# A change to a kernel

A Trainium2 kernel in Tile for eight cores. Each change is traced through the code before it is run; then its result is given, and at the end why.

## The inputs

From the reference program:

~~~python
kernel_name = 'mk_sandwich_d1_jaxref_r4_856e08'
~~~

The reference program's inputs, by name, type and shape, before any split over the cores:

~~~text
L0_attn_hidden_states: bfloat16 [4, 1024, 512]
L0_attn_W_in: bfloat16 [512, 2048]
L0_attn_b_in: bfloat16 [2048]
L0_attn_conv_w: bfloat16 [4, 1024]
L0_attn_conv_b: bfloat16 [1024]
L0_attn_W_x: bfloat16 [1024, 160]
L0_attn_W_dt: bfloat16 [128, 1024]
L0_attn_b_dt: bfloat16 [1024]
L0_attn_W_out: bfloat16 [1024, 512]
L0_attn_b_out: bfloat16 [512]
L0_attn_a_log: bfloat16 [1024, 16]
L0_attn_d_param: bfloat16 [1024]
L0_ffn_SU_ug: bfloat16 [512]
L0_ffn_SU_dp: bfloat16 [2048]
L0_ffn_Wscale_ug: bfloat16 [4096]
L0_ffn_Wscale_dp: bfloat16 [512]
L0_ffn_W_up: bfloat16 [2048, 512]
L0_ffn_W_gate: bfloat16 [2048, 512]
L0_ffn_W_down: bfloat16 [512, 2048]
~~~

## The kernel

This version passes the check below.

~~~python
import numpy as np
import ml_dtypes
from concourse import mybir
import concourse.bass as bass
AF = mybir.ActivationFunctionType
ALU = mybir.AluOpType
BF = mybir.dt.bfloat16
F32 = mybir.dt.float32
G = [list(range(8))]
W8 = ("core_a", "core_b", "hbm")
EPS = 1e-5
def input_shard_spec():
    return {
        "L0_attn_conv_w": (None, W8),
        "L0_attn_conv_b": (W8,),
        "L0_attn_W_x": (W8, None),
        "L0_attn_W_dt": (None, W8),
        "L0_attn_b_dt": (W8,),
        "L0_attn_a_log": (W8, None),
        "L0_attn_d_param": (W8,),
        "L0_ffn_W_up": (W8, None),
        "L0_ffn_W_gate": (W8, None),
        "L0_ffn_W_down": (W8, None),
        "L0_ffn_Wscale_dp": (W8,),
    }
def _had(n):
    h = np.array([[1.0]], dtype=np.float32)
    while h.shape[0] < n:
        h = np.block([[h, h], [h, -h]])
    return h
def kernel(tc, ins, outs):
    nc = tc.nc
    out = outs[0]
    I = {k.split("_", 2)[2]: v for k, v in ins.items()}
    x = I["hidden_states"]
    consts = np.zeros((128, 320), dtype=np.float32)
    consts[:, 0:128] = np.eye(128)
    consts[:, 128:256] = _had(128)
    consts[np.arange(128), 256 + np.arange(128) % 64] = 1.0
    table = nc.inline_tensor(consts.astype(ml_dtypes.bfloat16), name="consts")
    H4 = _had(4)
    pid = nc.sync.partition_id()
    from contextlib import ExitStack
    with ExitStack() as es:
        cp = es.enter_context(tc.sbuf_pool(name="cp", bufs=1))
        wp = es.enter_context(tc.sbuf_pool(name="wp", bufs=2))
        psm = es.enter_context(tc.psum_pool(name="psm", bufs=2))
        psd = es.enter_context(tc.psum_pool(name="psd", bufs=2))
        psy = es.enter_context(tc.psum_pool(name="psy", bufs=1))
        dp = es.enter_context(tc.tile_pool(name="dp", bufs=2, space=bass.MemoryType.DRAM))
        def misc(name, dt=F32, n=512):
            return psm.tile([128, n], dt, name=name, tag="misc")
        cst = cp.tile([128, 320], BF, name="cst")
        nc.scalar.dma_start(out=cst[:], in_=table[:])
        ident, had, mask = cst[:, 0:128], cst[:, 128:256], cst[:, 256:320]
        xo = cp.tile([128, 4, 512], BF, name="xo")
        for b0, b1 in ((0, 1), (1, 4)):
            for h in range(2):
                nc.sync.dma_start(
                    out=xo[64 * h:64 * h + 64, b0:b1, :],
                    in_=x[b0:b1, bass.ds(pid * 64 + 512 * h, 64), :].rearrange("b q f -> q b f"),
                )
            if b0 == 0:
                wi = cp.tile([128, 4, 256], BF, name="wi")
                bi = cp.tile([128, 2], BF, name="bi")
                for g in range(2):
                    nc.sync.dma_start(
                        out=wi[:, :, 128 * g:128 * g + 128],
                        in_=I["W_in"][:, bass.ds(pid * 128 + 1024 * g, 128)].rearrange("(c p) d -> p c d", p=128),
                    )
                for g in range(2):
                    nc.sync.dma_start(out=bi[:, g:g + 1], in_=I["b_in"][bass.ds(pid * 128 + 1024 * g, 128)].rearrange("(p o) -> p o", o=1))
        vec = cp.tile([128, 7], BF, name="vec")
        nc.scalar.dma_start(out=vec[:, 0:4], in_=I["conv_w"][:, :].rearrange("k d -> d k"))
        for j, k in enumerate(("conv_b", "b_dt", "d_param")):
            nc.scalar.dma_start(out=vec[:, 4 + j:5 + j], in_=I[k][:].rearrange("(p o) -> p o", o=1))
        wx = cp.tile([128, 160], BF, name="wx")
        nc.scalar.dma_start(out=wx[:], in_=I["W_x"][:, :])
        wdt = cp.tile([128, 128], BF, name="wdt")
        nc.sync.dma_start(out=wdt[:], in_=I["W_dt"][:, :])
        alog = cp.tile([128, 16], BF, name="alog")
        nc.sync.dma_start(out=alog[:], in_=I["a_log"][:, :])
        wo = cp.tile([128, 8, 512], BF, name="wo")
        bo = cp.tile([1, 512], BF, name="bo")
        wuwd = wp.tile([128, 4096], BF, name="wuwd", tag="og", bufs=1)
        wu = wuwd[:, 0:2048].rearrange("p (i f) -> p i f", i=4)
        wdn = wuwd[0:64, 2048:4096]
        fv = cp.tile([128, 38], BF, name="fv")
        wsd = cp.tile([64, 1], BF, name="wsd")
        def late_loads_1():
            for g, k in enumerate(("W_up", "W_gate")):
                nc.sync.dma_start(out=wu[:, 2 * g:2 * g + 2, :], in_=I[k][:, :].rearrange("(i p) f -> p i f", p=128))
            nc.sync.dma_start(out=fv[:, 36:38], in_=I["Wscale_ug"][bass.ds(pid * 256 + 2048, 256)].rearrange("(c p) -> p c", p=128))
            nc.sync.dma_start(out=wdn, in_=I["W_down"][:, :])
            nc.sync.dma_start(out=wsd[:], in_=I["Wscale_dp"][:].rearrange("(p o) -> p o", o=1))
        def late_loads_2():
            nc.sync.dma_start(out=fv[:, 0:4], in_=I["SU_ug"][:].rearrange("(c p) -> p c", p=128))
            nc.sync.dma_start(out=fv[:, 4:20], in_=I["SU_dp"][:].rearrange("(c p) -> p c", p=128))
            nc.sync.dma_start(out=fv[:, 20:36], in_=I["Wscale_ug"][0:2048].rearrange("(c p) -> p c", p=128))
            nc.sync.dma_start(out=bo[:], in_=I["b_out"][:].rearrange("(o f) -> o f", o=1))
            for j in range(4):
                nc.sync.dma_start(out=wo[:, 2 * j:2 * j + 2, :], in_=I["W_out"][256 * j:256 * j + 256, :].rearrange("(c p) f -> p c f", p=128))
        nhalf = cp.tile([128, 4], F32, name="nhalf")
        nc.vector.memset(nhalf[:], -0.5)
        ones = cp.tile([1, 128], BF, name="ones")
        nc.vector.memset(ones[:], 1.0)
        hid = [cp.tile([128, 1027], BF, name=f"hid{i}") for i in range(2)]
        for hh in hid:
            nc.vector.memset(hh[:, 0:3], 0.0)
        pay = cp.tile([128, 256], BF, name="pay")
        nc.vector.memset(pay[:, 128:256], 0.0)
        vecf = cp.tile([128, 7], F32, name="vecf")
        diag = cp.tile([128, 5, 128], BF, name="diag")
        A = cp.tile([128, 16], F32, name="A")
        mean1 = cp.tile([128, 4], F32, name="mean1")
        nmean1 = cp.tile([128, 4], F32, name="nmean1")
        rstd1 = cp.tile([128, 4], F32, name="rstd1")
        S = {}
        W = {}
        def small(name, n=1):
            return wp.tile([128, n], F32, name=name, tag=name)
        def ln1_stats(b0, b1):
            v1 = small("v1", 4)
            for b in range(b0, b1):
                st = small("st", 6)
                mv = small("mv", 2)
                nc.vector.bn_stats(st[:], xo[:, b, :])
                nc.vector.bn_aggr(mv[:], st[:])
                nc.vector.tensor_copy(mean1[:, b:b + 1], mv[:, 0:1])
                nc.vector.tensor_scalar(v1[:, b:b + 1], mv[:, 1:2], EPS, None, ALU.add)
            nc.gpsimd.tensor_tensor(rstd1[:, b0:b1], v1[:, b0:b1], nhalf[:, b0:b1], ALU.pow)
            nc.vector.tensor_scalar(nmean1[:, b0:b1], mean1[:, b0:b1], -1.0, None, ALU.mult)
        def collective(key, outs_, sems=1):
            c = tc.collective(replica_groups=G, shared_outs=[t[:] for t in outs_], sems=sems)
            S[key] = (c, c.__enter__())
            return S[key][1]
        def close(key):
            S.pop(key)[0].__exit__(None, None, None)
        def a_norm(b):
            xn = wp.tile([128, 512], BF, name="xn", tag="xn", bufs=1)
            nc.vector.tensor_scalar(xn[:], xo[:, b, :], mean1[:, b:b + 1], rstd1[:, b:b + 1], ALU.subtract, ALU.mult)
            pt = psm.tile([128, 4, 128], BF, name="pt", tag="misc")
            for c in range(4):
                nc.tensor.transpose(pt[:, c, :], xn[:, 128 * c:128 * c + 128], ident)
            xt = wp.tile([128, 4, 128], BF, name="xt", tag="xt", bufs=1)
            nc.scalar.copy(xt[:], pt[:])
            S["xt", b] = xt
        def c1_ready(b):
            S["xg", b] = wp.tile([128, 8, 4, 128], BF, name="xg", tag="xg", bufs=1)
            collective("c1", [S["xg", b]])
        def c1_go(b):
            cc, xg = S["c1"][1], S["xg", b]
            inc = cc.remote_dma_broadcast_einops(
                xg[:].rearrange("p r c q -> p r (c q)"), S.pop(("xt", b))[:].rearrange("p c q -> p (c q)"),
                remote_sem=cc.sems[0], repeat="R p f -> S p R f")
            cc.wait_inc(cc.sems[0], inc, acquire=[xg[:]])
            close("c1")
        def a_hid(b):
            hd, xg = hid[b % 2], S["xg", b]
            for h in range(2):
                ph = misc("ph")
                for c in range(4):
                    nc.tensor.matmul(ph[:].rearrange("p (r q) -> p r q", r=8), wi[:, c, 0:128],
                                     xg[:, :, c, 64 * h:64 * h + 64], start=c == 0, stop=c == 3)
                nc.scalar.activation(hd[:, 3 + 512 * h:515 + 512 * h], ph[:], AF.Identity, bias=bi[:, 0:1])
        def a_conv(b):
            hd = hid[b % 2]
            cv = S["cv", b] = wp.tile([128, 8, 2, 64], BF, name="cv", tag="cv")
            for h in range(2):
                pc = misc("pc")
                for k in range(4):
                    nc.tensor.matmul(pc[:], diag[:, k, :], hd[:, k + 512 * h:k + 512 * h + 512], start=k == 0, stop=k == 3)
                nc.scalar.activation(cv[:, :, h, :], pc[:].rearrange("p (s q) -> p s q", s=8), AF.Silu, bias=vec[:, 4:5])
        def a_gate(b):
            xg = S.pop(("xg", b))
            sg = S["sg", b] = wp.tile([128, 1024], BF, name="sg", tag="sg")
            for h in range(2):
                pg = misc("pg")
                for c in range(4):
                    nc.tensor.matmul(pg[:].rearrange("p (r q) -> p r q", r=8), wi[:, c, 128:256],
                                     xg[:, :, c, 64 * h:64 * h + 64], start=c == 0, stop=c == 3)
                nc.scalar.activation(sg[:, 512 * h:512 * h + 512], pg[:], AF.Silu, bias=bi[:, 1:2])
        def a_xp(b):
            xp = S["xp", b] = wp.tile([128, 8, 160], BF, name="xp", tag="xp", bufs=1)
            cvr = S["cv", b][:].rearrange("p s h q -> p s (h q)")
            for s0, s1 in ((0, 3), (3, 6), (6, 8)):
                pp = misc("pp")
                for s in range(s0, s1):
                    nc.tensor.matmul(pp[:, 160 * (s - s0):160 * (s - s0) + 160], cvr[:, s, :], wx[:], start=True, stop=True)
                nc.scalar.copy(xp[:, s0:s1, :].rearrange("p s f -> p (s f)"), pp[:, 0:160 * (s1 - s0)])
        def c2_ready(b):
            S["xr", b] = wp.tile([128, 8, 160], BF, name="xr", tag="xr", bufs=1)
            collective("c2", [S["xr", b]])
        def c2_go(b):
            cc, xr = S["c2"][1], S["xr", b]
            inc = cc.remote_dma_broadcast_einops(xr[:], S.pop(("xp", b))[:], remote_sem=cc.sems[0], rearrange="R p S f -> S p R f")
            cc.wait_inc(cc.sems[0], inc, acquire=[xr[:]])
            close("c2")
        def a_red(b):
            xr = S.pop(("xr", b))
            pr = misc("pr")
            for r in range(8):
                nc.tensor.matmul(pr[:, 0:128], xr[:, r, 0:128], ident, start=r == 0, stop=r == 7)
            for r in range(8):
                nc.tensor.matmul(pr[0:16, 128:256], xr[:, r, 144:160], ident, start=r == 0, stop=r == 7)
            for r in range(8):
                nc.tensor.matmul(pr[:, 256:272], ident, xr[:, r, 128:144], start=r == 0, stop=r == 7)
            nc.scalar.copy(pay[:, 0:128], pr[:, 0:128])
            nc.scalar.copy(pay[0:16, 128:256], pr[0:16, 128:256])
            bd = S["bd", b] = wp.tile([128, 16, 64], BF, name="bd", tag="xp", bufs=1)
            nc.vector.tensor_tensor(bd[:], pr[:, 256:272, None].to_broadcast([128, 16, 64]),
                                    mask[:, None, :].to_broadcast([128, 16, 64]), ALU.mult)
        def c3_ready(b):
            S["pyg", b] = wp.tile([128, 8, 256], BF, name="pyg", tag="pyg", bufs=1)
            S["bdg", b] = [wp.tile([128, 8, 4, 64], BF, name="bdg", tag="bdg", bufs=6) for _ in range(4)]
            collective("c3", [S["pyg", b]] + S["bdg", b], sems=5)
        def c3_go(b):
            cc, pyg, bdg, bd = S["c3"][1], S["pyg", b], S["bdg", b], S.pop(("bd", b))
            i0 = cc.remote_dma_broadcast_einops(pyg[:], pay[:], remote_sem=cc.sems[0], repeat="R p f -> S p R f")
            i1 = [cc.remote_dma_broadcast_einops(
                bdg[j][:].rearrange("p r n t -> p r (n t)"), bd[:, 4 * j:4 * j + 4, :].rearrange("p n t -> p (n t)"),
                remote_sem=cc.sems[1 + j], repeat="R p f -> S p R f") for j in range(4)]
            cc.wait_inc(cc.sems[0], i0, acquire=[pyg[:]])
            for j in range(4):
                cc.wait_inc(cc.sems[1 + j], i1[j], acquire=[bdg[j][:]])
            close("c3")
        def a_cd(b):
            pyg = S["pyg", b]
            cd = S["cd", b] = dp.tile([16, 1024], BF, name="cd", tag="cd")
            for h in range(2):
                nc.sync.dma_start(
                    out=cd[:, 512 * h:512 * h + 512].rearrange("n (r q) -> n r q", r=8),
                    in_=pyg[0:16, :, 128 + 64 * h:192 + 64 * h])
        def a_cb(b, j):
            t = S["cb", b, j] = wp.tile([128, 2, 1024], BF, name="cb", tag="cb", bufs=5)
            nc.sync.dma_start(
                out=t[:].rearrange("p n t -> p (n t)"),
                in_=S["cd", b][2 * j:2 * j + 2, :].rearrange("n t -> (n t)").rearrange("(o f) -> o f", o=1).to_broadcast([128, 2048]))
        def a_delta(b):
            pyg = S["pyg", b]
            dl = S["dl", b] = wp.tile([128, 1024], F32, name="dl", tag="dl")
            for h in range(2):
                pd = misc("pd")
                nc.tensor.matmul(pd[:].rearrange("p (r q) -> p r q", r=8), wdt[:], pyg[:, :, 64 * h:64 * h + 64], start=True, stop=True)
                nc.scalar.activation(dl[:, 512 * h:512 * h + 512], pd[:], AF.Softplus, bias=vec[:, 5:6])
        def a_dx(b):
            dx = S["dx", b] = wp.tile([128, 8, 2, 64], BF, name="dx", tag="dx", bufs=1)
            nc.vector.tensor_tensor(dx[:].rearrange("p r h q -> p h r q"), S["dl", b][:].rearrange("p (h r q) -> p h r q", h=2, r=8),
                                    S["cv", b][:].rearrange("p r h q -> p h r q"), ALU.mult)
        def a_dxt(b):
            px = psm.tile([128, 8, 128], BF, name="px", tag="misc")
            dxr = S.pop(("dx", b))[:].rearrange("p r h q -> p r (h q)")
            for r in range(8):
                nc.tensor.transpose(px[:, r, :], dxr[:, r, :], ident)
            dxt = S["dxt", b] = wp.tile([128, 8, 128], BF, name="dxt", tag="dxt")
            nc.scalar.copy(dxt[:], px[:])
        def p_up_scale():
            wsg = cp.tile([128, 2], F32, name="wsg")
            nc.vector.tensor_scalar(wsg[:], fv[:, 36:38], float(512 ** -0.5), None, ALU.mult)
            for i in range(2):
                nc.vector.tensor_scalar(wu[:, 2 + i, :], wu[:, 2 + i, :], wsg[:, i:i + 1], None, ALU.mult)
        def p_up_t():
            wos = S["wos"] = wp.tile([128, 4, 2, 256], BF, name="wos", tag="act", bufs=2)
            for i in range(4):
                pw = psm.tile([128, 4, 128], BF, name="pw", tag="misc")
                for c in range(4):
                    nc.tensor.transpose(pw[:, c, :], wu[:, i, 128 * c:128 * c + 128], ident)
                nc.scalar.copy(wos[:, :, i // 2, 128 * (i % 2):128 * (i % 2) + 128], pw[:])
        def c6_ready():
            W["wug"] = cp.tile([128, 8, 4, 2, 256], BF, name="wug")
            collective("c6", [W["wug"]])
        def c6_go():
            cc, wug = S["c6"][1], W["wug"]
            inc = cc.remote_dma_broadcast_einops(
                wug[:].rearrange("p r c g i -> p r (c g i)"), S.pop("wos")[:].rearrange("p c g i -> p (c g i)"),
                remote_sem=cc.sems[0], repeat="R p f -> S p R f")
            cc.wait_inc(cc.sems[0], inc, acquire=[wug[:]])
            close("c6")
        def p_dn_scale():
            wsf = cp.tile([64, 1], F32, name="wsf")
            nc.vector.tensor_copy(wsf[:], wsd[:])
            nc.vector.tensor_scalar(wdn, wdn, wsf[:, 0:1], None, ALU.mult)
        def p_dn_t():
            pw = psm.tile([128, 16, 64], BF, name="pw2", tag="misc")
            for c in range(16):
                nc.tensor.transpose(pw[:, c, :], wdn[:, 128 * c:128 * c + 128], ident[0:64, 0:64])
            b0 = S["b0"] = wp.tile([128, 1024], F32, name="b0", tag="act", bufs=2)
            nc.scalar.copy(b0[:], pw[:].rearrange("p c o -> p (c o)"))
        def p_dn_fly(eng):
            b0 = S.pop("b0")
            b1 = wp.tile([128, 1024], F32, name="b1", tag="da", bufs=3)
            bb = S["bb"] = wp.tile([128, 1024], BF, name="bb", tag="fo", bufs=1)
            src, dst = b0, b1
            for s in range(4):
                hh = 64 << s
                d = bb if s == 3 else dst
                sv = src[:].rearrange("p (a two f) -> p a two f", two=2, f=hh)
                dv = d[:].rearrange("p (a two f) -> p a two f", two=2, f=hh)
                eng.tensor_tensor(dv[:, :, 0, :], sv[:, :, 0, :], sv[:, :, 1, :], ALU.add)
                eng.tensor_tensor(dv[:, :, 1, :], sv[:, :, 0, :], sv[:, :, 1, :], ALU.subtract)
                src, dst = d, src
        def p_dn_h():
            rsc = cp.tile([128, 16], F32, name="rsc")
            nc.vector.tensor_tensor(rsc[:], fv[:, 4:20], fv[:, 20:36], ALU.mult)
            nc.vector.tensor_scalar(rsc[:], rsc[:], float(2.0 ** -10), None, ALU.mult)
            wdo = S["wdo"] = wp.tile([128, 16, 64], BF, name="wdo", tag="x1", bufs=1)
            bb = S.pop("bb")
            for h in range(2):
                ph = misc("phd")
                nc.tensor.matmul(ph[:], had, bb[:, 512 * h:512 * h + 512], start=True, stop=True)
                nc.vector.tensor_tensor(wdo[:, 8 * h:8 * h + 8, :], ph[:].rearrange("p (c o) -> p c o", c=8),
                                        rsc[:, 8 * h:8 * h + 8, None].to_broadcast([128, 8, 64]), ALU.mult)
        def c7_ready():
            W["wdg"] = cp.tile([128, 8, 16, 64], BF, name="wdg")
            collective("c7", [W["wdg"]])
        def c7_go():
            cc, wdg = S["c7"][1], W["wdg"]
            inc = cc.remote_dma_broadcast_einops(
                wdg[:].rearrange("p r c o -> p r (c o)"), S.pop("wdo")[:].rearrange("p c o -> p (c o)"),
                remote_sem=cc.sems[0], repeat="R p f -> S p R f")
            cc.wait_inc(cc.sems[0], inc, acquire=[wdg[:]])
            close("c7")
        def p_hsu():
            suf = cp.tile([128, 8], F32, name="suf")
            nc.vector.tensor_copy(suf[:, 0:4], fv[:, 0:4])
            nc.vector.tensor_scalar(suf[:, 4:8], fv[:, 0:4], -1.0, None, ALU.mult)
            hsu = W["hsu"] = cp.tile([128, 8, 128], BF, name="hsu")
            for j in range(8):
                nc.vector.tensor_scalar(hsu[:, j, :], had, suf[:, j:j + 1], None, ALU.mult)
        def p_wo():
            ws = cp.tile([128, 8], F32, name="ws")
            nc.vector.tensor_reduce(ws[:], wo[:], mybir.AxisListType.X, ALU.add)
            nc.vector.tensor_scalar(ws[:], ws[:], 1.0 / 512, None, ALU.mult)
            for r in range(8):
                nc.vector.tensor_scalar(wo[:, r, :], wo[:, r, :], ws[:, r:r + 1], None, ALU.subtract)
            bs = cp.tile([1, 1], F32, name="bs")
            nc.vector.tensor_reduce(bs[:], bo[:], mybir.AxisListType.X, ALU.add)
            nc.vector.tensor_scalar(bs[:], bs[:], 1.0 / 512, None, ALU.mult)
            nc.vector.tensor_scalar(bo[:], bo[:], bs[:, 0:1], None, ALU.subtract)
        def rstd_of(ss, tag):
            ve = small(tag + "e")
            rs = small(tag + "r")
            nc.vector.tensor_scalar(ve[:], ss[:], 1.0 / 512, EPS, ALU.mult, ALU.add)
            nc.gpsimd.tensor_tensor(rs[:], ve[:], nhalf[:, 0:1], ALU.pow)
            return rs
        def c4_ready(b):
            S["yr", b] = wp.tile([128, 8, 128], BF, name="yr", tag="yr", bufs=1)
            collective("c4", [S["yr", b]])
        def c4_go(b):
            cc, yr = S["c4"][1], S["yr", b]
            inc = cc.remote_dma_broadcast_einops(yr[:], S.pop(("yg", b))[:], remote_sem=cc.sems[0], rearrange="R p S f -> S p R f")
            cc.wait_inc(cc.sems[0], inc, acquire=[yr[:]])
            close("c4")
        def f_out(b):
            yr = S.pop(("yr", b))
            po = S["po", b] = misc("po")
            nc.tensor.matmul(po[:], ones[:], bo[:], start=True, stop=False)
            for r in range(8):
                nc.tensor.matmul(po[:], yr[:, r, :], wo[:, r, :], start=False, stop=r == 7)
            jk = wp.tile([128, 512], BF, name="jk", tag="sf")
            ss = small("ss2")
            nc.scalar.activation(jk[:], po[:], AF.Square, accum_out=ss[:])
            S["rs2", b] = rstd_of(ss, "l2")
        def f_x1(b):
            x1 = S["x1", b] = wp.tile([128, 512], F32, name="x1", tag="x1", bufs=1)
            nc.vector.scalar_tensor_tensor(x1[:], S.pop(("po", b))[:], S.pop(("rs2", b))[:, 0:1], xo[:, b, :], ALU.mult, ALU.add)
            jk = wp.tile([128, 512], BF, name="jk", tag="sf")
            ss = small("ss3")
            nc.scalar.activation(jk[:], x1[:], AF.Square, bias=nmean1[:, b:b + 1], accum_out=ss[:])
            S["rs3", b] = rstd_of(ss, "l3")
        def f_xm(b):
            xm = wp.tile([128, 512], BF, name="xm", tag="xn", bufs=1)
            nc.vector.tensor_scalar(xm[:], S["x1", b][:], mean1[:, b:b + 1], S.pop(("rs3", b))[:, 0:1], ALU.subtract, ALU.mult)
            pt = psm.tile([128, 4, 128], BF, name="pt2", tag="misc")
            for c in range(4):
                nc.tensor.transpose(pt[:, c, :], xm[:, 128 * c:128 * c + 128], ident)
            xt = S["xt2", b] = wp.tile([128, 4, 128], BF, name="xt2", tag="xt", bufs=1)
            nc.scalar.copy(xt[:], pt[:])
        def f_had(b):
            xt = S.pop(("xt2", b))
            ph = misc("phx")
            for k in range(4):
                for c in range(4):
                    nc.tensor.matmul(ph[:, 128 * k:128 * k + 128], W["hsu"][:, c + (0 if H4[k, c] > 0 else 4), :],
                                     xt[:, c, :], start=c == 0, stop=c == 3)
            hx = S["hx", b] = wp.tile([128, 4, 128], BF, name="hx", tag="hx", bufs=1)
            nc.scalar.copy(hx[:], ph[:].rearrange("p (k q) -> p k q", k=4))
            S["act", b] = wp.tile([128, 16, 128], BF, name="act", tag="act", bufs=2)
        def f_gu(b, grp):
            hx, act = S["hx", b], S["act", b]
            pgu = []
            for g in (1, 0):
                pq = misc("pq")
                for j in range(4):
                    ch = 4 * grp + j
                    for c in range(4):
                        nc.tensor.matmul(pq[:, 128 * j:128 * j + 128],
                                         W["wug"][:, ch // 2, c, g, 128 * (ch % 2):128 * (ch % 2) + 128],
                                         hx[:, c, :], start=c == 0, stop=c == 3)
                pgu.append(pq)
            sf = wp.tile([128, 512], BF, name="sf", tag="sf")
            nc.scalar.activation(sf[:], pgu[0][:], AF.Silu)
            nc.vector.tensor_tensor(act[:, 4 * grp:4 * grp + 4, :].rearrange("p c q -> p (c q)"), pgu[1][:], sf[:], ALU.mult)
        def f_down(b):
            act = S.pop(("act", b))
            pf = S["pf", b] = misc("pf")
            for c in range(16):
                nc.tensor.matmul(pf[:].rearrange("p (r o) -> p r o", r=8), act[:, c, :], W["wdg"][:, :, c, :], start=c == 0, stop=c == 15)
            st = small("st", 6)
            mv = S["mv4", b] = small("mv", 2)
            nc.vector.bn_stats(st[:], pf[:])
            nc.vector.bn_aggr(mv[:], st[:])
            ve = small("l4e")
            rs = S["rs4", b] = small("l4r")
            nc.vector.tensor_scalar(ve[:], mv[:, 1:2], EPS, None, ALU.add)
            nc.gpsimd.tensor_tensor(rs[:], ve[:], nhalf[:, 0:1], ALU.pow)
        def f_ob(b):
            mv, rs = S.pop(("mv4", b)), S.pop(("rs4", b))
            fo = wp.tile([128, 512], F32, name="fo", tag="fo", bufs=1)
            nc.vector.tensor_scalar(fo[:], S.pop(("pf", b))[:], mv[:, 0:1], rs[:, 0:1], ALU.subtract, ALU.mult)
            ob = S["ob", b] = wp.tile([128, 512], BF, name="ob", tag="ob", bufs=1)
            nc.vector.tensor_tensor(ob[:], fo[:], S.pop(("x1", b))[:], ALU.add)
        def c5_ready(b):
            S["og", b] = wp.tile([128, 8, 512], BF, name="og", tag="og", bufs=1)
            collective("c5", [S["og", b]])
        def c5_go(b):
            cc, og = S["c5"][1], S["og", b]
            inc = cc.remote_dma_broadcast_einops(og[:], S.pop(("ob", b))[:], remote_sem=cc.sems[0], repeat="R p f -> S p R f")
            cc.wait_inc(cc.sems[0], inc, acquire=[og[:]])
            close("c5")
        def f_store(b):
            og = S.pop(("og", b))
            for h in range(2):
                nc.sync.dma_start(
                    out=out[b, 512 * h:512 * h + 512, :].rearrange("(r q) f -> q r f", r=8),
                    in_=og[64 * h:64 * h + 64, :, :])
        def s_exp(g):
            b, n = divmod(g, 16)
            da = S["da", g] = wp.tile([128, 1024], F32, name="da", tag="da", bufs=3)
            nc.scalar.activation(da[:], S["dl", b][:], AF.Exp, scale=A[:, n:n + 1])
        def s_dbx(g):
            b, n = divmod(g, 16)
            pb = S["pb", g] = psd.tile([128, 1024], F32, name="pb", tag="pb")
            dxt, bdg = S["dxt", b], S["bdg", b]
            for r in range(8):
                for h in range(2):
                    nc.tensor.matmul(pb[:, 512 * h + 64 * r:512 * h + 64 * r + 64],
                                     dxt[64 * h:64 * h + 64, r, :], bdg[n // 4][64 * h:64 * h + 64, r, n % 4, :], start=True, stop=True)
        def s_scan(g):
            hs = S["hs", g] = wp.tile([128, 1024], BF, name="hs", tag="hs", bufs=2)
            nc.vector.tensor_tensor_scan(hs[:], S.pop(("da", g))[:], S.pop(("pb", g))[:], 0.0, ALU.mult, ALU.add)
        def s_hc(g, eng):
            b, n = divmod(g, 16)
            hc = S["hc", g] = wp.tile([128, 1024], BF, name="hc", tag="hc", bufs=2)
            eng.tensor_tensor(hc[:], S.pop(("hs", g))[:], S["cb", b, n // 2][:, n % 2, :], ALU.mult)
        def s_sum(g):
            b, n = divmod(g, 16)
            if n == 0:
                ya = S["ya"] = psy.tile([128, 1024], F32, name="ya", tag="ya")
                for h in range(2):
                    nc.tensor.matmul(ya[:, 512 * h:512 * h + 512].rearrange("p (s q) -> p s q", s=8), diag[:, 4, :],
                                     S["cv", b][:, :, h, :], start=True, stop=False)
            hc = S.pop(("hc", g))
            for h in range(2):
                nc.tensor.matmul(S["ya"][:, 512 * h:512 * h + 512], ident, hc[:, 512 * h:512 * h + 512], start=False, stop=n == 15)
        def s_yg(b):
            yg = S["yg", b] = wp.tile([128, 8, 128], BF, name="yg", tag="yg", bufs=1)
            nc.vector.tensor_tensor(yg[:].rearrange("p s (h q) -> p h s q", h=2),
                                    S.pop("ya")[:].rearrange("p (h s q) -> p h s q", h=2, s=8),
                                    S["sg", b][:].rearrange("p (h s q) -> p h s q", h=2, s=8), ALU.mult)
        ET = mybir.EngineType
        with tc.manual_schedule(engines={ET.PE, ET.Activation, ET.DVE, ET.Pool, ET.SP}):
            late_loads_1()
            ln1_stats(0, 1)
            a_norm(0)
            c1_ready(0)
            nc.scalar.activation(A[:], alog[:], AF.Exp)
            c1_go(0)
            nc.vector.tensor_copy(vecf[:], vec[:])
            for j in range(5):
                nc.vector.tensor_scalar(diag[:, j, :], ident, vecf[:, (0, 1, 2, 3, 6)[j]:(1, 2, 3, 4, 7)[j]], None, ALU.mult)
            nc.vector.tensor_scalar(A[:], A[:], -1.0, None, ALU.mult)
            ln1_stats(1, 4)
            p_up_scale()
            p_dn_scale()
            a_hid(0)
            c2_ready(0)
            a_conv(0)
            a_xp(0)
            c2_go(0)
            late_loads_2()
            a_gate(0)
            p_dn_t()
            p_dn_fly(nc.vector)
            c3_ready(0)
            a_red(0)
            c3_go(0)
            a_norm(1)
            p_up_t()
            a_cd(0)
            a_delta(0)
            a_dx(0)
            a_dxt(0)
            for j in range(5):
                a_cb(0, j)
            s_exp(0)
            s_exp(1)
            s_dbx(0)
            c1_ready(1)
            c1_go(1)
            p_dn_h()
            p_hsu()
            side = {}
            def at(g, f, *a):
                side.setdefault(g, []).append((f, a))
            at(1, p_wo)
            for b in range(4):
                o = 16 * b
                for j in (5, 6, 7):
                    at(o + 2 * j - 8, a_cb, b, j)
                if b < 3:
                    at(o + 0, a_hid, b + 1)
                    at(o + 1, a_conv, b + 1)
                    at(o + 2, a_gate, b + 1)
                    at(o + 3, a_xp, b + 1)
                    at(o + 3, c2_ready, b + 1)
                    at(o + 4, c2_go, b + 1)
                    at(o + 6, a_red, b + 1)
                    at(o + 7, c3_ready, b + 1)
                    at(o + 8, c3_go, b + 1)
                    at(o + 9, a_cd, b + 1)
                    at(o + 10, a_delta, b + 1)
                    at(o + 11, a_dx, b + 1)
                    at(o + 12, a_dxt, b + 1)
                    for j in range(5):
                        at(o + (10, 11, 12, 14, 16)[j], a_cb, b + 1, j)
                    if b < 2:
                        at(o + 8, a_norm, b + 2)
                        at(o + 9, c1_ready, b + 2)
                        at(o + 10, c1_go, b + 2)
                if b == 0:
                    at(o + 11, c6_ready)
                    at(o + 12, c6_go)
                    at(o + 14, c7_ready)
                    at(o + 15, c7_go)
                if b < 3:
                    f = o + 16
                    at(f + 1, s_yg, b)
                    at(f + 1, c4_ready, b)
                    at(f + 2, c4_go, b)
                    at(f + 4, f_out, b)
                    at(f + 5, f_x1, b)
                    at(f + 6, f_xm, b)
                    at(f + 7, f_had, b)
                    at(f + 9, f_gu, b, 0)
                    at(f + 10, f_gu, b, 1)
                    at(f + 11, f_gu, b, 2)
                    at(f + 12, f_gu, b, 3)
                    at(f + 13, f_down, b)
                    at(f + 14, f_ob, b)
                    at(f + 14, c5_ready, b)
                    at(f + 15, c5_go, b)
                    at(f + 17, f_store, b)
            def run(g):
                for f, a in side.pop(g, []):
                    f(*a)
            for g in range(64):
                if g + 2 < 64:
                    s_exp(g + 2)
                if g + 1 < 64:
                    s_dbx(g + 1)
                s_scan(g)
                s_hc(g, nc.vector if g == 63 else nc.gpsimd)
                if g > 0 and g % 16 != 1:
                    s_sum(g - 1)
                run(g)
                if g % 16 == 1:
                    s_sum(g - 1)
            s_sum(63)
            for g in sorted(side):
                run(g)
            c4_ready(3)
            s_yg(3)
            c4_go(3)
            f_out(3)
            f_x1(3)
            f_xm(3)
            f_had(3)
            for grp in range(4):
                f_gu(3, grp)
            c5_ready(3)
            f_down(3)
            f_ob(3)
            c5_go(3)
            f_store(3)
~~~

## The check

Each version is built for the chip and then run in the instruction-level simulator with its race detector on. The run must end, and the outputs must be finite and agree with the reference within bounds. A version can fail by a data race, a semaphore race, a deadlock, NaN or inf, wrong values, a read of memory that it has not written, or a refusal by the build. The simulator fills memory that was never written with NaN and refuses most reads of bytes that still belong to an earlier tile. Tile gives a tile its slot at its first write; tiles of one tag take their slots in the order in which the code first writes them, while other ready work may be reordered; a deadlock over slots is found when the kernel is built.

## Change 1, to the kernel above

~~~diff
--- before.py
+++ after.py
@@ -131,7 +131,7 @@
             nc.gpsimd.tensor_tensor(rstd1[:, b0:b1], v1[:, b0:b1], nhalf[:, b0:b1], ALU.pow)
             nc.vector.tensor_scalar(nmean1[:, b0:b1], mean1[:, b0:b1], -1.0, None, ALU.mult)
         def collective(key, outs_, sems=1):
-            c = tc.collective(replica_groups=G, shared_outs=[t[:] for t in outs_], sems=sems)
+            c = tc.collective(replica_groups=G, shared_outs=[t[:] for t in outs_], sems=sems, stream=key)
             S[key] = (c, c.__enter__())
             return S[key][1]
         def close(key):
@@ -158,6 +158,8 @@
         def a_hid(b):
             hd, xg = hid[b % 2], S["xg", b]
             for h in range(2):
+                if h:
+                    yield 1
                 ph = misc("ph")
                 for c in range(4):
                     nc.tensor.matmul(ph[:].rearrange("p (r q) -> p r q", r=8), wi[:, c, 0:128],
@@ -170,6 +172,8 @@
                 pc = misc("pc")
                 for k in range(4):
                     nc.tensor.matmul(pc[:], diag[:, k, :], hd[:, k + 512 * h:k + 512 * h + 512], start=k == 0, stop=k == 3)
+                if h == 0:
+                    yield 1
                 nc.scalar.activation(cv[:, :, h, :], pc[:].rearrange("p (s q) -> p s q", s=8), AF.Silu, bias=vec[:, 4:5])
         def a_gate(b):
             xg = S.pop(("xg", b))
@@ -205,6 +209,7 @@
                 nc.tensor.matmul(pr[0:16, 128:256], xr[:, r, 144:160], ident, start=r == 0, stop=r == 7)
             for r in range(8):
                 nc.tensor.matmul(pr[:, 256:272], ident, xr[:, r, 128:144], start=r == 0, stop=r == 7)
+            yield 1
             nc.scalar.copy(pay[:, 0:128], pr[:, 0:128])
             nc.scalar.copy(pay[0:16, 128:256], pr[0:16, 128:256])
             bd = S["bd", b] = wp.tile([128, 16, 64], BF, name="bd", tag="xp", bufs=1)
@@ -213,16 +218,15 @@
         def c3_ready(b):
             S["pyg", b] = wp.tile([128, 8, 256], BF, name="pyg", tag="pyg", bufs=1)
             S["bdg", b] = [wp.tile([128, 8, 4, 64], BF, name="bdg", tag="bdg", bufs=6) for _ in range(4)]
-            collective("c3", [S["pyg", b]] + S["bdg", b], sems=5)
+            collective("c3", [S["pyg", b]] + S["bdg", b], sems=2)
         def c3_go(b):
             cc, pyg, bdg, bd = S["c3"][1], S["pyg", b], S["bdg", b], S.pop(("bd", b))
             i0 = cc.remote_dma_broadcast_einops(pyg[:], pay[:], remote_sem=cc.sems[0], repeat="R p f -> S p R f")
             i1 = [cc.remote_dma_broadcast_einops(
                 bdg[j][:].rearrange("p r n t -> p r (n t)"), bd[:, 4 * j:4 * j + 4, :].rearrange("p n t -> p (n t)"),
-                remote_sem=cc.sems[1 + j], repeat="R p f -> S p R f") for j in range(4)]
+                remote_sem=cc.sems[1], repeat="R p f -> S p R f") for j in range(4)]
             cc.wait_inc(cc.sems[0], i0, acquire=[pyg[:]])
-            for j in range(4):
-                cc.wait_inc(cc.sems[1 + j], i1[j], acquire=[bdg[j][:]])
+            cc.wait_inc(cc.sems[1], sum(i1), acquire=[t[:] for t in bdg])
             close("c3")
         def a_cd(b):
             pyg = S["pyg", b]
@@ -232,7 +236,7 @@
                     out=cd[:, 512 * h:512 * h + 512].rearrange("n (r q) -> n r q", r=8),
                     in_=pyg[0:16, :, 128 + 64 * h:192 + 64 * h])
         def a_cb(b, j):
-            t = S["cb", b, j] = wp.tile([128, 2, 1024], BF, name="cb", tag="cb", bufs=5)
+            t = S["cb", b, j] = wp.tile([128, 2, 1024], BF, name="cb", tag="cb", bufs=4)
             nc.sync.dma_start(
                 out=t[:].rearrange("p n t -> p (n t)"),
                 in_=S["cd", b][2 * j:2 * j + 2, :].rearrange("n t -> (n t)").rearrange("(o f) -> o f", o=1).to_broadcast([128, 2048]))
@@ -341,6 +345,7 @@
             ve = small(tag + "e")
             rs = small(tag + "r")
             nc.vector.tensor_scalar(ve[:], ss[:], 1.0 / 512, EPS, ALU.mult, ALU.add)
+            yield 1
             nc.gpsimd.tensor_tensor(rs[:], ve[:], nhalf[:, 0:1], ALU.pow)
             return rs
         def c4_ready(b):
@@ -351,33 +356,32 @@
             inc = cc.remote_dma_broadcast_einops(yr[:], S.pop(("yg", b))[:], remote_sem=cc.sems[0], rearrange="R p S f -> S p R f")
             cc.wait_inc(cc.sems[0], inc, acquire=[yr[:]])
             close("c4")
-        def f_out(b):
+        def f_mid(b):
             yr = S.pop(("yr", b))
-            po = S["po", b] = misc("po")
+            po = misc("po")
             nc.tensor.matmul(po[:], ones[:], bo[:], start=True, stop=False)
             for r in range(8):
                 nc.tensor.matmul(po[:], yr[:, r, :], wo[:, r, :], start=False, stop=r == 7)
             jk = wp.tile([128, 512], BF, name="jk", tag="sf")
             ss = small("ss2")
             nc.scalar.activation(jk[:], po[:], AF.Square, accum_out=ss[:])
-            S["rs2", b] = rstd_of(ss, "l2")
-        def f_x1(b):
+            rs2 = yield from rstd_of(ss, "l2")
             x1 = S["x1", b] = wp.tile([128, 512], F32, name="x1", tag="x1", bufs=1)
-            nc.vector.scalar_tensor_tensor(x1[:], S.pop(("po", b))[:], S.pop(("rs2", b))[:, 0:1], xo[:, b, :], ALU.mult, ALU.add)
+            nc.vector.scalar_tensor_tensor(x1[:], po[:], rs2[:, 0:1], xo[:, b, :], ALU.mult, ALU.add)
+            yield 1
             jk = wp.tile([128, 512], BF, name="jk", tag="sf")
             ss = small("ss3")
             nc.scalar.activation(jk[:], x1[:], AF.Square, bias=nmean1[:, b:b + 1], accum_out=ss[:])
-            S["rs3", b] = rstd_of(ss, "l3")
-        def f_xm(b):
+            rs3 = yield from rstd_of(ss, "l3")
             xm = wp.tile([128, 512], BF, name="xm", tag="xn", bufs=1)
-            nc.vector.tensor_scalar(xm[:], S["x1", b][:], mean1[:, b:b + 1], S.pop(("rs3", b))[:, 0:1], ALU.subtract, ALU.mult)
+            nc.vector.tensor_scalar(xm[:], x1[:], mean1[:, b:b + 1], rs3[:, 0:1], ALU.subtract, ALU.mult)
+            yield 1
             pt = psm.tile([128, 4, 128], BF, name="pt2", tag="misc")
             for c in range(4):
                 nc.tensor.transpose(pt[:, c, :], xm[:, 128 * c:128 * c + 128], ident)
-            xt = S["xt2", b] = wp.tile([128, 4, 128], BF, name="xt2", tag="xt", bufs=1)
+            xt = wp.tile([128, 4, 128], BF, name="xt2", tag="xt", bufs=1)
             nc.scalar.copy(xt[:], pt[:])
-        def f_had(b):
-            xt = S.pop(("xt2", b))
+            yield 1
             ph = misc("phx")
             for k in range(4):
                 for c in range(4):
@@ -386,10 +390,10 @@
             hx = S["hx", b] = wp.tile([128, 4, 128], BF, name="hx", tag="hx", bufs=1)
             nc.scalar.copy(hx[:], ph[:].rearrange("p (k q) -> p k q", k=4))
             S["act", b] = wp.tile([128, 16, 128], BF, name="act", tag="act", bufs=2)
-        def f_gu(b, grp):
+        def f_gu(b, g0):
             hx, act = S["hx", b], S["act", b]
-            pgu = []
-            for g in (1, 0):
+            sfs = []
+            def proj(g, grp):
                 pq = misc("pq")
                 for j in range(4):
                     ch = 4 * grp + j
@@ -397,27 +401,34 @@
                         nc.tensor.matmul(pq[:, 128 * j:128 * j + 128],
                                          W["wug"][:, ch // 2, c, g, 128 * (ch % 2):128 * (ch % 2) + 128],
                                          hx[:, c, :], start=c == 0, stop=c == 3)
-                pgu.append(pq)
-            sf = wp.tile([128, 512], BF, name="sf", tag="sf")
-            nc.scalar.activation(sf[:], pgu[0][:], AF.Silu)
-            nc.vector.tensor_tensor(act[:, 4 * grp:4 * grp + 4, :].rearrange("p c q -> p (c q)"), pgu[1][:], sf[:], ALU.mult)
+                return pq
+            for grp in (g0, g0 + 1):
+                pq = proj(1, grp)
+                sf = wp.tile([128, 512], BF, name="sf", tag="sf")
+                nc.scalar.activation(sf[:], pq[:], AF.Silu)
+                sfs.append(sf)
+            yield 1
+            for grp, sf in zip((g0, g0 + 1), sfs):
+                pq = proj(0, grp)
+                nc.vector.tensor_tensor(act[:, 4 * grp:4 * grp + 4, :].rearrange("p c q -> p (c q)"), pq[:], sf[:], ALU.mult)
         def f_down(b):
             act = S.pop(("act", b))
-            pf = S["pf", b] = misc("pf")
+            pf = misc("pf")
             for c in range(16):
                 nc.tensor.matmul(pf[:].rearrange("p (r o) -> p r o", r=8), act[:, c, :], W["wdg"][:, :, c, :], start=c == 0, stop=c == 15)
+                if c == 7:
+                    yield 1
             st = small("st", 6)
-            mv = S["mv4", b] = small("mv", 2)
+            mv = small("mv", 2)
             nc.vector.bn_stats(st[:], pf[:])
             nc.vector.bn_aggr(mv[:], st[:])
             ve = small("l4e")
-            rs = S["rs4", b] = small("l4r")
+            rs = small("l4r")
             nc.vector.tensor_scalar(ve[:], mv[:, 1:2], EPS, None, ALU.add)
+            yield 1
             nc.gpsimd.tensor_tensor(rs[:], ve[:], nhalf[:, 0:1], ALU.pow)
-        def f_ob(b):
-            mv, rs = S.pop(("mv4", b)), S.pop(("rs4", b))
             fo = wp.tile([128, 512], F32, name="fo", tag="fo", bufs=1)
-            nc.vector.tensor_scalar(fo[:], S.pop(("pf", b))[:], mv[:, 0:1], rs[:, 0:1], ALU.subtract, ALU.mult)
+            nc.vector.tensor_scalar(fo[:], pf[:], mv[:, 0:1], rs[:, 0:1], ALU.subtract, ALU.mult)
             ob = S["ob", b] = wp.tile([128, 512], BF, name="ob", tag="ob", bufs=1)
             nc.vector.tensor_tensor(ob[:], fo[:], S.pop(("x1", b))[:], ALU.add)
         def c5_ready(b):
@@ -447,7 +458,7 @@
                     nc.tensor.matmul(pb[:, 512 * h + 64 * r:512 * h + 64 * r + 64],
                                      dxt[64 * h:64 * h + 64, r, :], bdg[n // 4][64 * h:64 * h + 64, r, n % 4, :], start=True, stop=True)
         def s_scan(g):
-            hs = S["hs", g] = wp.tile([128, 1024], BF, name="hs", tag="hs", bufs=2)
+            hs = S["hs", g] = wp.tile([128, 1024], BF, name="hs", tag="hs", bufs=3)
             nc.vector.tensor_tensor_scan(hs[:], S.pop(("da", g))[:], S.pop(("pb", g))[:], 0.0, ALU.mult, ALU.add)
         def s_hc(g, eng):
             b, n = divmod(g, 16)
@@ -483,9 +494,9 @@
             ln1_stats(1, 4)
             p_up_scale()
             p_dn_scale()
-            a_hid(0)
+            list(a_hid(0))
             c2_ready(0)
-            a_conv(0)
+            list(a_conv(0))
             a_xp(0)
             c2_go(0)
             late_loads_2()
@@ -493,7 +504,7 @@
             p_dn_t()
             p_dn_fly(nc.vector)
             c3_ready(0)
-            a_red(0)
+            list(a_red(0))
             c3_go(0)
             a_norm(1)
             p_up_t()
@@ -501,7 +512,7 @@
             a_delta(0)
             a_dx(0)
             a_dxt(0)
-            for j in range(5):
+            for j in range(4):
                 a_cb(0, j)
             s_exp(0)
             s_exp(1)
@@ -513,83 +524,82 @@
             side = {}
             def at(g, f, *a):
                 side.setdefault(g, []).append((f, a))
-            at(1, p_wo)
+            def run(g):
+                todo = sorted(side.pop(g, []), key=lambda e: getattr(e[0], '__name__', '')[-3:] != "_go")
+                while todo:
+                    f, a = todo.pop(0)
+                    it = f if a is None else f(*a)
+                    if it is not None:
+                        k = next(it, 0)
+                        if k:
+                            side.setdefault(g + k, []).append((it, None))
+            def now(f, *a):
+                it = f(*a)
+                if it is not None:
+                    for _ in it:
+                        pass
+            at(0, p_wo)
+            at(0, c6_ready)
+            at(1, c6_go)
+            at(5, c7_ready)
+            at(6, c7_go)
             for b in range(4):
                 o = 16 * b
-                for j in (5, 6, 7):
-                    at(o + 2 * j - 8, a_cb, b, j)
+                for j in range(4, 8):
+                    at(o + 2 * j - 7, a_cb, b, j)
                 if b < 3:
                     at(o + 0, a_hid, b + 1)
-                    at(o + 1, a_conv, b + 1)
-                    at(o + 2, a_gate, b + 1)
-                    at(o + 3, a_xp, b + 1)
-                    at(o + 3, c2_ready, b + 1)
-                    at(o + 4, c2_go, b + 1)
-                    at(o + 6, a_red, b + 1)
-                    at(o + 7, c3_ready, b + 1)
-                    at(o + 8, c3_go, b + 1)
-                    at(o + 9, a_cd, b + 1)
-                    at(o + 10, a_delta, b + 1)
-                    at(o + 11, a_dx, b + 1)
-                    at(o + 12, a_dxt, b + 1)
-                    for j in range(5):
-                        at(o + (10, 11, 12, 14, 16)[j], a_cb, b + 1, j)
+                    at(o + 2, a_conv, b + 1)
+                    at(o + 3, a_gate, b + 1)
+                    at(o + 4, a_xp, b + 1)
+                    at(o + 4, c2_ready, b + 1)
+                    at(o + 5, c2_go, b + 1)
+                    at(o + 7, a_red, b + 1)
+                    at(o + 8, c3_ready, b + 1)
+                    at(o + 9, c3_go, b + 1)
+                    at(o + 11, a_cd, b + 1)
+                    at(o + 11, a_delta, b + 1)
+                    at(o + 12, a_dx, b + 1)
+                    at(o + 13, a_dxt, b + 1)
+                    for j in range(4):
+                        at(o + (12, 13, 14, 15)[j], a_cb, b + 1, j)
                     if b < 2:
-                        at(o + 8, a_norm, b + 2)
-                        at(o + 9, c1_ready, b + 2)
-                        at(o + 10, c1_go, b + 2)
-                if b == 0:
-                    at(o + 11, c6_ready)
-                    at(o + 12, c6_go)
-                    at(o + 14, c7_ready)
-                    at(o + 15, c7_go)
+                        at(o + 9, a_norm, b + 2)
+                        at(o + 10, c1_ready, b + 2)
+                        at(o + 11, c1_go, b + 2)
                 if b < 3:
                     f = o + 16
                     at(f + 1, s_yg, b)
                     at(f + 1, c4_ready, b)
                     at(f + 2, c4_go, b)
-                    at(f + 4, f_out, b)
-                    at(f + 5, f_x1, b)
-                    at(f + 6, f_xm, b)
-                    at(f + 7, f_had, b)
-                    at(f + 9, f_gu, b, 0)
-                    at(f + 10, f_gu, b, 1)
-                    at(f + 11, f_gu, b, 2)
-                    at(f + 12, f_gu, b, 3)
-                    at(f + 13, f_down, b)
-                    at(f + 14, f_ob, b)
-                    at(f + 14, c5_ready, b)
-                    at(f + 15, c5_go, b)
-                    at(f + 17, f_store, b)
-            def run(g):
-                for f, a in side.pop(g, []):
-                    f(*a)
+                    at(f + 5, f_mid, b)
+                    at(f + 12, f_gu, b, 0)
+                    at(f + 14, f_gu, b, 2)
+                    at(f + 16, f_down, b)
+                    at(f + 18, c5_ready, b)
+                    at(f + 19, c5_go, b)
+                    at(f + 22, f_store, b)
             for g in range(64):
                 if g + 2 < 64:
                     s_exp(g + 2)
                 if g + 1 < 64:
                     s_dbx(g + 1)
                 s_scan(g)
+                if g > 1:
+                    s_sum(g - 2)
+                run(g)
                 s_hc(g, nc.vector if g == 63 else nc.gpsimd)
-                if g > 0 and g % 16 != 1:
-                    s_sum(g - 1)
-                run(g)
-                if g % 16 == 1:
-                    s_sum(g - 1)
+            s_sum(62)
             s_sum(63)
-            for g in sorted(side):
-                run(g)
+            while side:
+                run(min(side))
             c4_ready(3)
             s_yg(3)
             c4_go(3)
-            f_out(3)
-            f_x1(3)
-            f_xm(3)
-            f_had(3)
-            for grp in range(4):
-                f_gu(3, grp)
+            now(f_mid, 3)
+            now(f_gu, 3, 0)
+            now(f_gu, 3, 2)
             c5_ready(3)
-            f_down(3)
-            f_ob(3)
+            now(f_down, 3)
             c5_go(3)
             f_store(3)
~~~

### Trace

1. The hunks, in order.
   - `collective` gains `stream=key`.
   - `a_hid`, `a_conv`, `a_red`, `rstd_of`, `f_down` become generators with `yield 1`.
   - c3 goes from 5 semaphores to 2; four broadcasts share `cc.sems[1]`, with one wait on `sum(i1)`.
   - Tag `cb` goes from 5 to 4 slots.
   - `f_out`, `f_x1`, `f_xm`, `f_had` merge into `f_mid`; `f_ob` merges into `f_down`.
   - `f_gu` takes two groups per call: both gates, a yield, then both ups.
   - `hs` goes from 2 to 3 slots.
   - The driver gets a new `run` (`_go` entries first, generators re-queued), new trip numbers, `s_sum` two trips late, and `run(g)` before `s_hc(g)`.

2. Space. `cb` loses one slot of 2*1024*2 = 4096 bytes and `hs` gains one of 2048. Net SBUF falls by 2048 bytes per partition. PSUM: `misc` 2 banks, `pb` 2*2, `ya` 2, in all 8, unchanged.

3. Shared semaphore in c3. Can the wait be met by other increments? It waits for the total of all four broadcasts, so every increment must arrive before it passes. The Trainium skill's DMA page warns that a shared semaphore misleads at intermediate values; only the full total is waited for, and all four tiles are acquired there. Sources are `bd` quarters, written in `a_red` before. This closes.

4. Does each generator finish before its consumer? For b+1 with o=0: `a_hid` starts at trip 0, resumes at 1. `a_conv` starts at 2, its rest at 3. `a_gate` at 3, `a_xp` at 4. Resumed items are appended to the next trip's list. At trip 3, `a_conv`'s remainder emits `cv` h=0 activation and h=1; `a_xp` comes at 4. `a_red` runs at 7 and resumes at 8 with `pay` and `bd`; `c3_ready` at 8; `c3_go` at 9 pops `bd`. Order holds.

5. The sort puts names ending `_go` first, False before True. A generator has `__name__` too, such as `a_hid`; none ends in `_go`. At trip 2: `a_conv`; at 18, `c4_go(0)` with `a_conv(2)`. At 5, `c2_go(1)` then `c7_ready`. At trip 6, `c7_go` pops `wdo`, written in `p_dn_h` earlier. `c6_ready` at 0, `c6_go` at 1 pops `wos` from `p_up_t`. Each `_ready` is in an earlier trip than its `_go`.

6. Open collectives. c1 for b+2 opens at 10, after c3 closes at 9. c2 opens at 4, closes at 5. c5 for b=0 opens at 34, closes at 35; c4 for b=1 opens at 33, closes at 34, where the sort closes c4 before `c5_ready`. At 36, `c2_ready(3)` follows c5's close at 35. c7 opens at 5 after `c2_go` at 5 by the sort, and closes at 6. No two overlap in the code.

7. `s_sum(g-2)` runs before `run(g)`. Batch 0's last, s_sum(15), is at trip 17, before `s_yg(0)` at 17. s_sum(16) is at 18 and first writes the new `ya`, after `s_yg` has popped the old one. `s_hc(g)` at trip g, `hc` has 2 slots: hc(g) at trip g is written after s_sum(g-2) has been issued in the same trip. hs, 3 slots: hs(g+1) frees with hc(g-2). `pb` is unchanged. The tail `s_sum(62)`, `s_sum(63)` reads hc in order.

8. `cb` with 4 slots: writes in order. For b=0, j=0..3 before the loop; j=4 at o+1, 5 at 3, 6 at 5, 7 at 7; then b+1 j=0 at 12, 13, 14, 15. Tile j=4 needs slot of j=0, read by hc(0) and hc(1). At trip 1, `run(1)` issues the j=4 load before `s_hc(1)` is issued. Is the slot's release then behind the allocation in program order? The DMA is on `nc.sync`, and Pool's hc(1) is another queue. So SP waits for Pool hc(1). hc(1) needs hs(1) from DVE, and Pool order. Does anything between on SP block Pool? After j=4 there is nothing on SP before hc(1) in the code.

9. But does Tile accept a wait for a reader traced later than the new tile's first write? By step 8, `a_cb(0,4)` issues at trip 1 while `S["cb",0,0][:, 1, :]` is read by `s_hc(1)` afterwards in code. Under the manual schedule each listed engine keeps code order, so SP waits on a Pool instruction later in code; that is a cross-queue wait, not a cycle, provided hc(1) needs nothing after the load on SP. hc(1) needs hs(1), hc slot of hc(-1), none. Same for j=5 at trip 3 (hc(3) reads j=1), j=6 at 5, j=7 at 7. Next batch j=0 at 12 needs j=4 (hc 8, 9), done. The old kernel had `a_cb(0,5)` at trip 2 with slot j=0 last read at trip 1, always before. The tile's release is a record depending on all accessors, so a later reader is still counted.

10. The old code shows whether such a look-ahead occurs: `c1_ready(b)` takes `xg` with bufs=1 after its readers. `c5_ready(3)` before `f_down` takes `og`. `a_cb(1,4)` old at trip 16 needed slot of tile 4 of batch 0, read at hc(9). `s_exp(g+2)` takes `da` of g-1, after `s_scan(g-1)`. `s_dbx(g+1)` needs pb(g-1), scanned. None looks ahead in the old code, so step 9's case is new, though Pool and DVE can proceed on their own queues.

11. PSUM `misc`, 2 slots, with yields holding tiles. `f_mid` for b=0 starts at 21: po held 21 to 22 (x1 in the resume). `f_mid` trips: 21 po, 22 x1, 23 ss3, 24 xm, 25 pt, 26 hx. Against stage a of batch 2 (o=16): a_hid 16, 17; a_conv 18, 19; a_xp 20; a_red 23 holding pr to 24; a_norm 25; a_delta 27. At 21 and 22 no other misc. pr held at 23/24 with f_mid at 24 using none. At 25 `a_norm(3)` pt plus pt2: both free within the trip.

12. `f_gu(0,0)` at 28, 29; `f_gu(0,2)` at 30, 31. `f_down` at 32, 33, 34: pf is held from 32 to 34. Batch 3's `a_hid` at 32, 33, `a_conv` at 34. `a_conv(3)` starts at 34 with pc held across 34 to 35; pf's resume is appended at 34 after `a_conv` in the list. pf and pc take the two slots, and pf's reader needs none. At 33 `a_hid` h=1 takes one slot, freed by ACT. Nothing needs a third.

13. `sf` has 2 slots. `f_gu` holds both sf tiles over the yield: 28 to 29, 30 to 31. `f_mid(1)` starts at 37, its jk later. Fine. `xn`: f_xm at 24 and `a_norm(3)` at 25: xm is read by the transposes at 25 in `f_mid`'s resume, which is appended after `a_norm`. `a_norm(3)` is at o+9 = 25 for o=16, b+2 = 3. So at trip 25, `a_norm(3)` writes a new `xn` tile (tag `xn`, bufs=1) before the transposes reading `xm` are issued.

14. Does that close? DVE writes xn(3) only after PE's transposes of xm. PE order: `a_norm(3)`'s transposes of xn(3) are issued before `f_mid`'s transposes of xm, both on PE. PE waits for xn(3) from DVE, which waits for xm's release, whose readers stand behind on PE. That is a cycle. The list order at trip 25: `a_norm` was added to `side[25]` when the driver was built; the generator's resume is appended at run time. Check the trips: start 21 (`f+5`); yield in `rstd_of` to 22: pow, x1, yield; 23: jk, `ve`, yield in `rstd_of`; 24: pow, xm, yield; 25: transposes. Confirmed; `b < 2` with b=1 gives a_norm(3) at 25.

15. Can reordering escape? The manual schedule names PE and DVE, so their order follows the code. The xm tile's slot is held until its last accessor. The earlier `f_mid` tile is batch 0 and the trip is certain on every run, regardless of timing.

16. Forecast: semaphores and the stage-a order close; the `cb` look-ahead only crosses queues. The `xn` slot at trip 25 makes PE and DVE wait on each other, found as a slot deadlock when the kernel is built.

Verdict before the run: it deadlocks (chance of passing: 6 in 100).

### Result

The version deadlocked.

~~~text
concourse.bass_interp.DeadlockException: Deadlock detected!
Tile xn_1454 (needed by I-1455, InstTensorScalarPtr from kernel.py::141) is waiting for a slot of tag 'xn' (without tag= or offset=, a tile's tag is its name) of pool 'wp' (bufs=1); all of that tag's slots are held by xm_1420.
Tile cb_1658 (needed by I-1659, InstDMACopy from kernel.py::240) is waiting for a slot of tag 'cb' (without tag= or offset=, a tile's tag is its name) of pool 'wp' (bufs=4); all of that tag's slots are held by cb_1187, cb_1295, cb_1350, cb_1620.
If the tiles on a line above must be live at the same time, raise bufs= for their tag or give some of them another tag.
Core 0, ins I-1457, InstMatmult from kernel.py::144 deadlocked waiting for instruction I-1455, InstTensorScalarPtr from kernel.py::141 to complete in instruction I-1457
Core 0, ins I-1458, InstMatmult from kernel.py::144 deadlocked waiting for instruction I-1455, InstTensorScalarPtr from kernel.py::141 to complete in instruction I-1458
Core 0, ins I-1458, InstMatmult from kernel.py::144 deadlocked waiting for instruction I-1457, InstMatmult from kernel.py::144 to start in instruction I-1458
Core 0, ins I-1459, InstMatmult from kernel.py::144 deadlocked waiting for instruction I-1458, InstMatmult from kernel.py::144 to start in instruction I-1459
Core 0, ins I-1460, InstMatmult from kernel.py::144 deadlocked waiting for instructi
~~~

## Trying a fix

Steps 13 and 14 of the trace already found this fault: `xn_1454` is the `a_norm(3)` tile of trip 25, `xm_1420` is the `f_mid(0)` tile of trip 24, and the waiting matmults I-1457 to I-1459 are transposes of `a_norm(3)`. The `cb_1658` line is likely a consequence, since PE is stopped at trip 25.

~~~diff
--- before.py
+++ after.py
@@ -565,7 +565,7 @@
                         at(o + (12, 13, 14, 15)[j], a_cb, b + 1, j)
                     if b < 2:
-                        at(o + 9, a_norm, b + 2)
-                        at(o + 10, c1_ready, b + 2)
-                        at(o + 11, c1_go, b + 2)
+                        at(o + 11, a_norm, b + 2)
+                        at(o + 12, c1_ready, b + 2)
+                        at(o + 13, c1_go, b + 2)
                 if b < 3:
                     f = o + 16
~~~

`f_mid(0)` ends at trip 26, so `a_norm(3)` at 27 finds both the `xn` and the `xt` slot with all readers already in PE order. c1 opens at 12 and 28, closes at 13 and 29, beside no other open collective, and `a_hid` reads `xg` at 16 and 32. No memory is added. The remaining risk is a fault that the deadlock hid, in the `cb` look-ahead, the shared c3 semaphore or the named streams. Chance of passing: 77 in 100.

The patched version passed the check.

The run confirms the cure, and since `cb` was left alone, its line was a consequence. The patched version was not run on a chip. The patch gives up two trips of lead for `a_norm`, `c1_ready` and `c1_go`. For b=0 the move was not needed for this fault, as no `f_mid` runs at trip 9. The run does not test either move alone. A second `xn` slot would be another place to mend, untried.

## Why change 1 failed

The rule: a slot is freed only after every accessor of its tile, and a tile of the same tag that is written earlier in the code keeps its turn. It closes a cycle here because `xn` has `bufs=1` and `tc.manual_schedule` keeps the issue order on PE. Before the change, `f_xm` wrote `xm` and issued its transposes in one call at trip 22, with `a_norm(3)` at 24, so no other writer of the tag could come between.

On a chip. The build stops while the instructions are being ordered, so no program exists and nothing reaches a chip.

The trace in hindsight. The forecast was right, by the real cause. Steps 13 and 14 decided it, with trips 24 and 25 correct.

Step 10 is false: "needed slot of tile 4 of batch 0, read at hc(9)". With five slots, `a_cb(1,4)` is the thirteenth tile and takes the slot of tile 7 of batch 0, read by hc(14) and hc(15); its conclusion stands.

Step 11 is false: "both free within the trip". `a_norm(3)`'s transposes cannot run at all, and `xt2` needs the single `xt` slot, which `a_norm(3)`'s tile would keep until `c1_go` at trip 27.

The doubt of steps 8 and 9 about `cb` is settled: the patched version passed with that look-ahead. The shared c3 semaphore also stays there.

To carry over. When a function is split by yields, list by trip the first write and last use of each tile, and look for later tiles of its tag that are first written before that last use. Once the tag's slots are full, such a write closes a cycle if the last use of each tile that holds one stands behind it, or behind work that needs it, on an engine that keeps code order. Within a trip, entries listed by `at` before the loop precede resumes that `run` appends during it.
